# Attention phase: the residual-row loads and the finished-row stores of the first 24 token tiles move from the sync queue to the GpSimd queue

A Trainium2 kernel in raw Bass, reviewed for correctness before it was run.

## The reference

~~~python
import numpy as np
import jax
import jax.numpy as jnp
def _softmax(x, axis=-1):
    return jax.nn.softmax(x, axis=axis)
def _gelu(x):
    return jax.nn.gelu(x, approximate=True)
def _silu(x):
    return jax.nn.silu(x)
def _sigmoid(x):
    return jax.nn.sigmoid(x)
def _layernorm(x, axis=-1, eps=1e-05):
    m = jnp.mean(x, axis=axis, keepdims=True)
    v = jnp.var(x, axis=axis, keepdims=True)
    return (x - m) / jnp.sqrt(v + eps)
def _scatter_add(tgt, idx, src, axis=0):
    return tgt.at[idx].add(src)
def _segment_sum(src, seg, n):
    return jax.ops.segment_sum(src, seg, n)
kernel_name = 'mk_recurrent_d1_jaxref_r4_57ef6a'
def setup_inputs(seed: int=0):
    np.random.seed(seed)
    _w = jnp.asarray
    def _L0_attn_setup():
        import jax, jax.numpy as jnp
        import numpy as np
        import math
        NUM_HEADS = 8
        EMB = 256
        HEAD_DIM = 128
        B, T = (1, 1024)
        def sinusoidal_pe(T, d, dtype=jnp.float32):
            pos = jnp.arange(T, dtype=dtype)[:, None]
            inv_freq = jnp.exp(-math.log(10000.0) * jnp.arange(0, d, 2, dtype=dtype) / d)
            ang = pos * inv_freq[None, :]
            pe = jnp.zeros((T, d), dtype=dtype)
            pe = pe.at[:, 0::2].set(jnp.sin(ang))
            pe = pe.at[:, 1::2].set(jnp.cos(ang))
            return pe
        key = jax.random.key(seed)
        ks = jax.random.split(key, 6)
        s = lambda fan_in: 1.0 / math.sqrt(fan_in)
        x = jax.random.normal(ks[0], (B, T, EMB), dtype=jnp.float32)
        Wq = jax.random.normal(ks[1], (EMB, NUM_HEADS * HEAD_DIM), dtype=jnp.float32) * s(EMB)
        bq = jax.random.normal(ks[2], (NUM_HEADS * HEAD_DIM,), dtype=jnp.float32) * s(EMB)
        Wkv = jax.random.normal(ks[3], (EMB, 2 * HEAD_DIM), dtype=jnp.float32) * s(EMB)
        bkv = jax.random.normal(ks[4], (2 * HEAD_DIM,), dtype=jnp.float32) * s(EMB)
        Wo = jax.random.normal(ks[5], (NUM_HEADS * HEAD_DIM, EMB), dtype=jnp.float32) * s(NUM_HEADS * HEAD_DIM)
        return {'x': x, 'Wq': Wq, 'bq': bq, 'Wkv': Wkv, 'bkv': bkv, 'Wo': Wo}
    _L0_attn_in = _L0_attn_setup()
    def _L0_ffn_setup():
        import jax, jax.numpy as jnp
        import numpy as np
        NEG_INF = -1e+30
        def _moe_forward(x, router_w, router_b, w1, b1, w2, b2, top_k=2):
            B, S, D = x.shape
            E = router_w.shape[1]
            logits = jnp.einsum('bsd,de->bse', x, router_w) + router_b
            top_vals, top_idx = jax.lax.top_k(logits, top_k)
            keep = jax.nn.one_hot(top_idx, E, dtype=logits.dtype).sum(-2) > 0
            sparse_logits = jnp.where(keep, logits, NEG_INF)
            gating = jax.nn.softmax(sparse_logits, axis=-1)
            xf = x.reshape(-1, D)
            gf = gating.reshape(-1, E)
            h = jax.nn.relu(jnp.einsum('td,edh->eth', xf, w1) + b1[:, None, :])
            y = jnp.einsum('eth,ehd->etd', h, w2) + b2[:, None, :]
            out = jnp.einsum('etd,te->td', y, gf)
            return out.reshape(B, S, D)
        key = jax.random.key(seed)
        ks = jax.random.split(key, 5)
        B, S, D, E, H = (2, 512, 256, 8, 1024)
        scale = 0.02
        return {'x': jax.random.normal(ks[0], (B, S, D), dtype=jnp.float32), 'router_w': jax.random.normal(ks[1], (D, E), dtype=jnp.float32) * scale, 'router_b': jnp.zeros((E,), dtype=jnp.float32), 'w1': jax.random.normal(ks[2], (E, D, H), dtype=jnp.float32) * scale, 'b1': jnp.zeros((E, H), dtype=jnp.float32), 'w2': jax.random.normal(ks[3], (E, H, D), dtype=jnp.float32) * scale, 'b2': jnp.zeros((E, D), dtype=jnp.float32)}
    _L0_ffn_in = _L0_ffn_setup()
    _d = {'L0_attn_x': _L0_attn_in['x'], 'L0_attn_Wq': _L0_attn_in['Wq'], 'L0_attn_bq': _L0_attn_in['bq'], 'L0_attn_Wkv': _L0_attn_in['Wkv'], 'L0_attn_bkv': _L0_attn_in['bkv'], 'L0_attn_Wo': _L0_attn_in['Wo'], 'L0_ffn_router_w': _L0_ffn_in['router_w'], 'L0_ffn_router_b': _L0_ffn_in['router_b'], 'L0_ffn_w1': _L0_ffn_in['w1'], 'L0_ffn_b1': _L0_ffn_in['b1'], 'L0_ffn_w2': _L0_ffn_in['w2'], 'L0_ffn_b2': _L0_ffn_in['b2']}
    _x0 = _d['L0_attn_x']
    _d['L0_attn_x'] = jax.random.normal(jax.random.fold_in(jax.random.key(seed), 1), (4, 1024, 256), dtype=_x0.dtype)
    del _x0
    return _d
def reference(L0_attn_x, L0_attn_Wq, L0_attn_bq, L0_attn_Wkv, L0_attn_bkv, L0_attn_Wo, L0_ffn_router_w, L0_ffn_router_b, L0_ffn_w1, L0_ffn_b1, L0_ffn_w2, L0_ffn_b2):
    def _L0_attn_ref(x, Wq, bq, Wkv, bkv, Wo):
        import jax, jax.numpy as jnp
        import numpy as np
        import math
        NUM_HEADS = 8
        EMB = 256
        HEAD_DIM = 128
        B, T = (1, 1024)
        def sinusoidal_pe(T, d, dtype=jnp.float32):
            pos = jnp.arange(T, dtype=dtype)[:, None]
            inv_freq = jnp.exp(-math.log(10000.0) * jnp.arange(0, d, 2, dtype=dtype) / d)
            ang = pos * inv_freq[None, :]
            pe = jnp.zeros((T, d), dtype=dtype)
            pe = pe.at[:, 0::2].set(jnp.sin(ang))
            pe = pe.at[:, 1::2].set(jnp.cos(ang))
            return pe
        Bsz, Tlen, E = x.shape
        q = (x @ Wq + bq).reshape(Bsz, Tlen, NUM_HEADS, HEAD_DIM)
        kv = x @ Wkv + bkv
        k, v = (kv[..., :HEAD_DIM], kv[..., HEAD_DIM:])
        q = jnp.transpose(q, (0, 2, 1, 3))
        pe = sinusoidal_pe(Tlen, HEAD_DIM, x.dtype)
        q = q + pe[None, None, :, :]
        k = k + pe[None, :, :]
        scale = 1.0 / math.sqrt(HEAD_DIM)
        scores = jnp.einsum('bhqd,bkd->bhqk', q, k) * scale
        causal = jnp.tril(jnp.ones((Tlen, Tlen), dtype=bool))
        scores = jnp.where(causal[None, None, :, :], scores, jnp.finfo(scores.dtype).min)
        probs = jax.nn.softmax(scores, axis=-1)
        attn = jnp.einsum('bhqk,bkd->bhqd', probs, v)
        out = jnp.transpose(attn, (0, 2, 1, 3)).reshape(Bsz, Tlen, NUM_HEADS * HEAD_DIM)
        return out @ Wo
    def _L0_ffn_ref(x, router_w, router_b, w1, b1, w2, b2):
        import jax, jax.numpy as jnp
        import numpy as np
        NEG_INF = -1e+30
        def _moe_forward(x, router_w, router_b, w1, b1, w2, b2, top_k=2):
            B, S, D = x.shape
            E = router_w.shape[1]
            logits = jnp.einsum('bsd,de->bse', x, router_w) + router_b
            top_vals, top_idx = jax.lax.top_k(logits, top_k)
            keep = jax.nn.one_hot(top_idx, E, dtype=logits.dtype).sum(-2) > 0
            sparse_logits = jnp.where(keep, logits, NEG_INF)
            gating = jax.nn.softmax(sparse_logits, axis=-1)
            xf = x.reshape(-1, D)
            gf = gating.reshape(-1, E)
            h = jax.nn.relu(jnp.einsum('td,edh->eth', xf, w1) + b1[:, None, :])
            y = jnp.einsum('eth,ehd->etd', h, w2) + b2[:, None, :]
            out = jnp.einsum('etd,te->td', y, gf)
            return out.reshape(B, S, D)
        return _moe_forward(x, router_w, router_b, w1, b1, w2, b2, top_k=2)
    x = L0_attn_x
    xn = _layernorm(x, axis=-1)
    s = _L0_attn_ref(xn, L0_attn_Wq, L0_attn_bq, L0_attn_Wkv, L0_attn_bkv, L0_attn_Wo)
    g = _silu(_L0_ffn_ref(xn, L0_ffn_router_w, L0_ffn_router_b, L0_ffn_w1, L0_ffn_b1, L0_ffn_w2, L0_ffn_b2))
    x = x + s * g
    return x
_drawn_inputs = setup_inputs
def setup_inputs(seed=0):
    import zlib
    import numpy as np
    out = dict(_drawn_inputs(seed))
    spreads = {'L0_ffn_router_b': (0.0, 0.8), 'L0_ffn_b1': (0.0, 0.8), 'L0_ffn_b2': (0.0, 0.8)}
    factors = {'L0_attn_Wq': 5.256,
     'L0_attn_bq': 8.0,
     'L0_attn_Wkv': 3.946,
     'L0_attn_bkv': 8.0,
     'L0_attn_Wo': 3.833,
     'L0_ffn_router_w': 4.453,
     'L0_ffn_w1': 5.74,
     'L0_ffn_w2': 4.607}
    for name, (base, spread) in spreads.items():
        noise = np.random.default_rng([zlib.crc32(name.encode()), seed]).standard_normal(out[name].shape)
        drawn = base * np.exp(spread * noise) if base else spread * noise
        out[name] = jnp.asarray(drawn.astype(out[name].dtype))
    for name, factor in factors.items():
        out[name] = (out[name] * factor).astype(out[name].dtype)
    return out
~~~

## The kernel before

This version passed the check below.

Parts that the change does not touch are left out, as marked.

~~~python
from contextlib import ExitStack
import numpy as np
import concourse.bass as bass
from concourse import mybir
F32, F16, BF16, I32, U32 = (mybir.dt.float32, mybir.dt.float16, mybir.dt.bfloat16, mybir.dt.int32,
                            mybir.dt.uint32)
ALU, ACT, AX = mybir.AluOpType, mybir.ActivationFunctionType, mybir.AxisListType
ds = bass.ds
P = 128
WS = 64.0
EPS = 1e-5
MASKED = -3.0e38
FAR = -3.0e38
LARGEST = 3.4028234e38
BANDED = range(10, 31)
HEADS, HD = 8, 128
BLK = 256
PASSES = ((0, 0), (0, 1), (1, 0))
C_ID, C_MASK, C_UP, C_E = 0, P, 2 * P, 3 * P
def constants(tokens, experts, seq):
    most = tokens // BLK
    pairs, units = tokens // P - 1, 2 * tokens // P + experts - 1
# ... lines 23 to 55 left out
def build(nc, x, wq, bq, wkv, bkv, wo, rw, rb, w1, b1, w2, b2, cst, pe, out):
    NB_, T, D = x.shape
    N = NB_ * T
    NT = N // P
    E, _, H = w1.shape
    DC, HT = D // P, H // P
    QT = T // P
    MOST = N // BLK
    TWIN = N // P - 1
    UNITS = 2 * N // P + E - 1
    NBLK = UNITS - TWIN
    C_TH, C_BL = C_E + E, C_E + E + 2 * MOST
    C_FU = C_BL + UNITS
    C_LN, C_TK = C_FU + NBLK, C_FU + NBLK + P
    C_TRI = C_TK + NT
    TRI = (NT + 1) * E
    CW = C_TRI + NT * E // P * TRI
    SC = float(HD) ** -0.25
    SLOTS = UNITS * P
    W1, W2 = DC * H, HT * D
    WE = 2 * W1 + 2 * W2
    B_Q, B_K = E * HT, E * HT + HEADS
    PIECES = 8
    FIRST = 2 * PIECES
    assert D == 256 and HD == P and BLK == 2 * P and T == 1024 and H == 1024 and E == 8
    xf = x.rearrange("b t d -> (b t) d").rearrange("(n p) d -> p n d", p=P)
    of = out.rearrange("b t d -> (b t) d").rearrange("(n p) d -> p n d", p=P)
    xp_d = nc.dram_tensor("xn_split", (N, 2 * D), F16, kind="Internal").ap()
    xp_v = xp_d.rearrange("(n p) d -> p n d", p=P)
    rows_d = nc.dram_tensor("expert_rows", (SLOTS, 2 * D), F16, kind="Internal").ap()
    y_d = nc.dram_tensor("expert_outputs", (SLOTS, D), F32, kind="Internal").ap()
    y_v = y_d.rearrange("(k p) d -> p k d", p=P)
    xT_d = nc.dram_tensor("xn_turned", (NB_ - 1, P, QT * 2 * DC * P), F16, kind="Internal").ap()
    kq_d = nc.dram_tensor("first_kq", (P, 4, 512), F32, kind="Internal").ap()
    wo_d = nc.dram_tensor("wo_split", (P, 2, HEADS, D), F16, kind="Internal").ap()
    kv_d = nc.dram_tensor("later_kv", (NB_ - 1, 2, P, 2, T), F16, kind="Internal").ap()
    def tensors(ctx):
        def pb(name, shape, dt):
            return ctx.enter_context(nc.psum_tensor(name, shape, dt))
        def sem(name):
            return ctx.enter_context(nc.semaphore(name))
# ... lines 97 to 138 left out
    wl = [whole.enter_context(nc.semaphore(f"w_loaded{i}")) for i in range(2)]
    ws_, wh_, wd_ = (whole.enter_context(nc.semaphore(s)) for s in ("w_scaled", "w_high", "w_done"))
    who_ = whole.enter_context(nc.semaphore("who_known"))
    own_ = whole.enter_context(nc.semaphore("owners_known"))
    wh0_ = whole.enter_context(nc.semaphore("first_w_high"))
    gx_ = [whole.enter_context(nc.semaphore(f"x_gathered{i}")) for i in range(4)]
    st_ = [whole.enter_context(nc.semaphore(f"x_kept{i}")) for i in range(4)]
    xs_ = whole.enter_context(nc.semaphore("xn_stored"))
    y_o = [whole.enter_context(nc.semaphore(f"y_stored{i}")) for i in range(3)]
    xk_ = whole.enter_context(nc.semaphore("xT_kept"))
    wk_ = whole.enter_context(nc.semaphore("wo_kept"))
    ld = [whole.enter_context(nc.semaphore(f"rows_in{i}")) for i in range(3)]
    pe_, kqs_, kql_, kqt_, kqa_, kqb_ = (whole.enter_context(nc.semaphore(s)) for s in (
        "positions_in", "kq_stored", "kq_loaded", "kq_positions", "kq_hi", "kq_lo"))
    eu_ = whole.enter_context(nc.semaphore("e_up"))
    kvp_, kvc_, kvh_, kvb_ = (whole.enter_context(nc.semaphore(s)) for s in (
        "kv_projected", "kv_copied", "kv_hi", "kv_lo"))
    kvs_ = [whole.enter_context(nc.semaphore(f"kv_stored{i}")) for i in range(3)]
    KV = (("K", 1, 0), ("K", 1, 1), ("K", 2, 0), ("V", 1, 0), ("K", 2, 1), ("K", 3, 0),
          ("K", 3, 1), ("V", 1, 1), ("V", 2, 0), ("V", 2, 1), ("V", 3, 0), ("V", 3, 1))
    KV_STORE = tuple(0 if r < 3 else 1 if r < 11 else 2 for r in range(len(KV)))
    AHEAD = 8
    WQ, WO = E * PIECES, E * PIECES + 4
    ALL = WO + 4
# ... lines 163 to 172 left out
    PLAIN = TWIN - (NBLK - TWIN)
    ORDER = list(range(PLAIN)) + [b for j in range(NBLK - TWIN) for b in (PLAIN + j, TWIN + j)]
# ... lines 175 to 177 left out
    FLOW = [m for n in range(NBLK) for m in units_of(n)]
# ... lines 179 to 247 left out
GROUPS = ((7,), (6, 0), (5, 1), (4, 2), (3,))
BUF = (0, 1, 0, 1, 2)
BACK = (3, 3, 2, 2, 5)
PAIRS = (3, 0, 2, 1)
GROUP_OF = {u: (i, sum(w + 1 for w in g[:g.index(u)]) * P) for i, g in enumerate(GROUPS) for u in g}
TURNED_ORDER = (1, 3, 0, 2, 4)
BLOCKS = tuple(sum(u + 1 for u in g) for g in GROUPS)
GROUP_AT = {i: sum(2 * BLOCKS[g] for g in TURNED_ORDER[:x]) for x, i in enumerate(TURNED_ORDER)}
TURNED_AT = {(u, c): GROUP_AT[i] + c * BLOCKS[i] + o // P for u, (i, o) in GROUP_OF.items() for c in range(2)}
# ... lines 257 to 283 left out
def routing(v, ctx, sem, psU, psY):
    T, QT, D, DC, E, NT, NBLK, UNITS, MOST, TWIN = (v[k] for k in ("T", "QT", "D", "DC", "E", "NT", "NBLK", "UNITS", "MOST", "TWIN"))
    SC, HT, PIECES, CW, C_TH, C_BL, C_FU, C_LN, C_TK, C_TRI, TRI = (v[k] for k in ("SC", "HT", "PIECES", "CW", "C_TH", "C_BL", "C_FU", "C_LN", "C_TK", "C_TRI", "TRI"))
    pos, who, gate, blk_e, bias, id16, idb, maskb, pe_sb = (v[k] for k in (
        "pos", "who", "gate", "blk_e", "bias", "id16", "idb", "maskb", "pe_sb"))
    xf, xp_v, xT_d, xTb_next, xs_, wh0_, halves = (v[k] for k in ("xf", "xp_v", "xT_d", "xTb_next", "xs_", "wh0_", "halves"))
    kq_d, kqs_, wq, wkv, wkv_p, pe_ = (v[k] for k in ("kq_d", "kqs_", "wq", "wkv", "wkv_p", "pe_"))
    bq, bkv, rw, rb, w1, b1, w2, cst, pe = (v[k] for k in ("bq", "bkv", "rw", "rb", "w1", "b1", "w2", "cst", "pe"))
    COLS, PER, HALF = 2 * NT, 8, NT // 2
    CHUNKS, TWOS, LOADS = COLS // PER, NT // 2, 8
    BY_POOL = (0, 2, 4, 6)
    BY_DMA = (1, 3, 5, 7, 9, 11)
    BY_PE = tuple(p for p in range(TWOS) if p not in BY_DMA)
    OUT_DVE = (TWOS - 3, TWOS - 1)
    PARTS = NT * E // P
    ROWS = E * HT + HEADS + 2
# ... lines 300 to 750 left out
    def on_sync(eng):
        for g in range(LOADS):
            eng.dma_start(x_all[:, 4 * g:4 * g + 4, :], xf[:, 4 * g:4 * g + 4, :]).then_inc(s_x[g], 16)
        eng.wait_ge(s_x[5], 16)
        eng.dma_start(w_raw[0][:, 0:4, :].rearrange("p (c g) n -> p c (g n)", c=DC), w1[0].rearrange("(c p) n -> p c n", p=P)).then_inc(s_w[0], 16)
# ... lines 756 to 784 left out
def experts(v, ctx, sem, psU, psY):
# ... lines 786 to 789 left out
    FIRST = v["FIRST"]
# ... lines 791 to 793 left out
    KQ_AT = {NBLK - 10 + 2 * r: r for r in range(4)}
    KV, KV_STORE, kv_f, kv_o, kv_d = (v[k] for k in ("KV", "KV_STORE", "kv_f", "kv_o", "kv_d"))
    kvp_, kvc_, kvh_, kvb_, kvs_ = (v[k] for k in ("kvp_", "kvc_", "kvh_", "kvb_", "kvs_"))
    KV_AT = {2 + r: r for r in range(len(KV))}
    R, U, PAIR = 2 * P, 6, HT // 2
# ... lines 799 to 1009 left out
def front(nc, v):
    with ExitStack() as ctx:
        def sem(name):
            return ctx.enter_context(nc.semaphore(name))
        psU = [ctx.enter_context(nc.psum_tensor(f"psU{i}", [P, 2, 2 * P], F32)) for i in range(6)]
        psY = [ctx.enter_context(nc.psum_tensor(f"psY{i}", [P, 2, 2 * P], F32)) for i in range(2)]
# ... lines 1016 to 1037 left out
def attention(nc, v):
    T, QT, D, DC, E, NT, NBLK, UNITS = (v[k] for k in ("T", "QT", "D", "DC", "E", "NT", "NBLK", "UNITS"))
    SC, HT, B_Q, B_K, W1, W2, WE, PIECES = (v[k] for k in ("SC", "HT", "B_Q", "B_K", "W1", "W2", "WE", "PIECES"))
    pos, gate, bias, idb, maskb, pe_sb = (v[k] for k in ("pos", "gate", "bias", "idb", "maskb", "pe_sb"))
    wkv_p, xT_d, y_d, xf, of, wq_p = (v[k] for k in ("wkv_p", "xT_d", "y_d", "xf", "of", "wq_late"))
    NH = 4 * HEADS
    TILES = NT - QT
    LAST = 5 * NH
    jobs = Jobs(NH)
    B_V, X_PARTS = B_K + 1, 8
    LEAD = HEADS + 1
    ENDING = [TILES + 2 * j + i for j in PAIRS for i in range(2)]
    with ExitStack() as ctx:
        area = Arena(nc, v["early"].at)
        def pb(name, shape, dt):
            return ctx.enter_context(nc.psum_tensor("b_" + name, shape, dt))
        def sem(name):
            return ctx.enter_context(nc.semaphore("b_" + name))
# ... lines 1056 to 1058 left out
        vp = [sb(f"vp{i}", [P, 2, QT, HD], F16) for i in range(2)]
        xr = [sb(f"x_row{i}", [P, D], F32) for i in range(3)]
        xTb = [v["xTb_next"], sb("xTb_other", [P, QT, 2 * DC, P], F16)]
        wo_p = sb("wo", [P, 2, HEADS, D], F16)
        q_at = area.at
        kp = [v["kp0"], sb("kp1", [P, 2, T], F16)]
        Q = [v["Q0"]] + [sb(f"Q{i}", [P, 2, T], F16) for i in range(1, 3)]
# ... lines 1066 to 1074 left out
        GD = sb("G_last", [P, QT, D], F32)
# ... lines 1076 to 1095 left out
        yl = [sem(f"y_in{i}") for i in range(3)]
        xq = [sem(f"x_in{i}") for i in range(3)]
        xo = [sem(f"x_out{i}") for i in range(3)]
        u0_, f_, th_, G_, ot_, oa_, xf_, fo_, fl_, wol = map(sem, (
            "f_first", "f_whole", "f_tanh", "f_gated", "o_gated", "o_added", "x_last_in", "last_out", "last_pair_out", "wo_in"))
        block = ctx.enter_context(nc.Block())
# ... lines 1102 to 1108 left out
        def _(eng):
# ... lines 1110 to 1194 left out
            def rows_out(j, h0, h1):
                ob = outs[(NH // HEADS - 1) % many]
                for i in (2 * j, 2 * j + 1):
                    dst = row_bank[j][:, (i % 2) * D:(i % 2 + 1) * D]
# ... lines 1199 to 1203 left out
                if h1 == HEADS:
                    mm.then_inc(ob_, 1)
            for n in range(NH):
                for i in range(5):
                    k = 5 * n + i
# ... lines 1209 to 1223 left out
            eng.wait_ge(ex_, LAST - 2)
            eng.wait_ge(al_, 2 * (NH - 2))
            rows_out(0, 0, HEADS - 2)
            o_tile(TILES - 1)
            eng.wait_ge(ex_, LAST - 1)
            eng.wait_ge(al_, 2 * (NH - 1))
            rows_out(0, HEADS - 2, HEADS - 1)
            rows_out(3, 0, HEADS - 1)
            values(NH - 1, 0)
            values(NH - 1, 1)
            rows_out(2, 0, HEADS - 1)
            eng.wait_ge(al_, 2 * (NH - 1) + 1)
            for s in (0, 1):
                rows_out(PAIRS[s], HEADS - 1, HEADS)
            values(NH - 1, 2)
            values(NH - 1, 3)
            rows_out(1, 0, HEADS - 1)
            eng.wait_ge(al_, 2 * NH)
            for s in (2, 3):
                rows_out(PAIRS[s], HEADS - 1, HEADS)
        @block.scalar
        def _(eng):
# ... lines 1246 to 1250 left out
                    i, o, w = wide(u)
                    at = 2 * (k % 4) + x
                    a = eng.activation(pr[k % 3][:, o:o + w], psS[BUF[i]][:, :, :].rearrange("p a n -> p (a n)")[:, o:o + w], ACT.Exp,
                                       bias=nmax[:, at:at + 1], scale=-1.0 if k // 5 in BANDED else 1.0, accum_out=rsum[:, at:at + 1])
                a.then_inc(ex_, 1)
            def o_high(n, half):
                if n >= 2 * HEADS and n % HEADS == 0 and half == 0:
                    eng.wait_ge(om_, n - HEADS)
                eng.wait_ge(pv_, 4 * n + 2 * half + 2)
                eng.activation(o_half(n, half, 0), o_bank[half], ACT.Identity, bias=bias[:, B_V:B_V + 1]).then_inc(ah_, 1)
            def job_high(q):
                kind, m, j = jobs.order[q]
                bank = job_bank[jobs.bank[q]]
                if kind == "V":
                    eng.wait_ge(jm_, q + 1)
                    eng.activation(vp[m % many][:, 0, 4 * j:4 * j + 4, :], bank.rearrange("p (t n) -> p t n", n=P),
                                   ACT.Copy, scale=1.0 / WS).then_inc(jh_, 1)
                else:
                    dst, col = (kp[m % many], B_K) if kind == "K" else (Q[m % 3], B_Q + m % HEADS)
                    eng.wait_ge(jp_, jobs.turned(q))
                    eng.activation(dst[:, 0, j * 512:(j + 1) * 512], bank, ACT.Identity,
                                   bias=bias[:, col:col + 1]).then_inc(jh_, 1)
            def high(k):
                eng.wait_ge(rc_, k + 1)
                if k >= 4:
                    eng.wait_ge(tph[k % 4], landed(k - 4))
                for x, u in enumerate(GROUPS[k % 5]):
                    _, o, w = wide(u)
                    at = 2 * (k % 4) + x
                    a = eng.activation(ph[k % 4][:, o:o + w], pr[k % 3][:, o:o + w], ACT.Copy, scale=rrec[:, at:at + 1])
                a.then_inc(ha_, 1)
            def weigh(c):
                s = c
                eng.wait_ge(yl[s % 3], 32 * (s // 3 + 1))
                if s >= 2:
                    eng.wait_ge(G_, s - 1)
                eng.activation(fb[s % 2][:, :], yg[s % 3][:, 0, :], ACT.Copy, scale=gate[:, 0, c:c + 1]).then_inc(u0_, 1)
            def next_x(b, part):
                if b >= 2 and part == 0:
                    eng.wait_ge(jm_, jobs.count("Q", HEADS * (b - 1) - 1))
                eng.dma_start(xTb[b % 2][:, part, :, :].rearrange("p h n -> p (h n)"),
                              xT_d[b - 1][:, part * 2 * DC * P:(part + 1) * 2 * DC * P]).then_inc(xl[b % 2], 16)
            def next_k(b, part):
                if part == 0:
                    for j, s in enumerate(v["kvs_"]):
                        eng.wait_ge(s, 16 * v["KV_STORE"].count(j))
                at = slice(part * 2 * P, (part + 1) * 2 * P)
                eng.dma_start(kp[b % many][:, :, at], v["kv_d"][b - 1, 0, :, :, at]).then_inc(kl_, 16)
            def tanh(c):
                s = c
                eng.wait_ge(f_, s + 1)
                eng.activation(thb[s % 2][:, :], fb[s % 2][:, :], ACT.Tanh, scale=0.5).then_inc(th_, 1)
            for k in range(LAST + 2):
                n, i = k // 5, k % 5
                if k - 1 in jobs.at:
                    job_high(jobs.at[k - 1])
                if k < LAST:
                    expo(k)
                    if n and i in (2, 4):
                        o_high(n - 1, i // 4)
                if 1 <= k <= LAST:
                    high(k - 1)
                if k < LAST and i in (1, 3) and n % HEADS < 4 and n + HEADS < NH:
                    next_x(n // HEADS + 1, n % HEADS * 2 + i // 2)
                if k < LAST and i in (1, 3) and n % HEADS in (4, 5) and n // HEADS + 1 < NH // HEADS:
                    next_k(n // HEADS + 1, n % HEADS * 2 - 8 + i // 2)
                if k < LAST and n >= LEAD:
                    if i == 1:
                        weigh(n - LEAD)
                    if i == 3:
                        tanh(n - LEAD)
            weigh(TILES - 1)
            tanh(TILES - 1)
            eng.wait_ge(ye_, 32 * QT)
            for x, c in enumerate(ENDING):
                eng.activation(ye[:, x, 0, :], ye[:, x, 0, :], ACT.Copy, scale=gate[:, 0, c:c + 1]).then_inc(ue_, 1)
            for x in range(QT):
                eng.wait_ge(fe_, x + 1)
                eng.activation(ye[:, x, 1, :], ye[:, x, 0, :], ACT.Tanh, scale=0.5).then_inc(te_, 1)
            for half in range(2):
                o_high(NH - 1, half)
        @block.vector
        def _(eng):
            def maxima(k):
                eng.wait_ge(sc_, k + 1)
                for x, u in enumerate(GROUPS[k % 5]):
                    i, o, w = wide(u)
                    at = 2 * (k % 4) + x
                    s = psS[BUF[i]][:, :, :].rearrange("p a n -> p (a n)")[:, o:o + w]
                    if k // 5 in BANDED:
                        a = eng.tensor_tensor_reduce(s, s, band[:, T - w:T], -1.0, LARGEST, ALU.add, ALU.min, nmax[:, at:at + 1])
                    else:
                        a = eng.tensor_reduce(nmax[:, at:at + 1], s, AX.X, ALU.max, negate=True)
                a.then_inc(mx_, 1)
            def job_positions(q):
                kind, m, j = jobs.order[q]
                if kind != "V":
                    bank = job_bank[jobs.bank[q]]
                    eng.wait_ge(jm_, q + 1)
                    eng.scalar_tensor_tensor(bank, bank, SC / WS, pe_sb[:, j * 512:(j + 1) * 512],
                                             ALU.mult, ALU.add).then_inc(jp_, 1)
            def job_low(q):
                kind, m, j = jobs.order[q]
                bank = job_bank[jobs.bank[q]]
                eng.wait_ge(jh_, q + 1)
                if kind == "V":
                    sl = slice(4 * j, 4 * j + 4)
                    eng.scalar_tensor_tensor(vp[m % many][:, 1, sl, :], bank.rearrange("p (t n) -> p t n", n=P), 1.0 / WS,
                                             vp[m % many][:, 0, sl, :], ALU.mult, ALU.subtract).then_inc(jl_, 1)
                else:
                    dst, col = (kp[m % many], B_K) if kind == "K" else (Q[m % 3], B_Q + m % HEADS)
                    sl = slice(j * 512, (j + 1) * 512)
                    eng.scalar_tensor_tensor(dst[:, 1, sl], bank, bias[:, col:col + 1], dst[:, 0, sl],
                                             ALU.add, ALU.subtract).then_inc(jl_, 1)
            def reciprocals(k):
                eng.wait_ge(ex_, k + 1)
                at = slice(2 * (k % 4), 2 * (k % 4) + len(GROUPS[k % 5]))
                eng.reciprocal(rrec[:, at], rsum[:, at]).then_inc(rc_, 1)
            def low(k):
                eng.wait_ge(ha_, k + 1)
                if k >= 4:
                    eng.wait_ge(tpl[k % 4], landed(k - 4))
                first = T
                for x, u in enumerate(GROUPS[k % 5]):
                    _, o, w = wide(u)
                    at = 2 * (k % 4) + x
                    a = eng.scalar_tensor_tensor(ph[k % 4][:, first + o:first + o + w], pr[k % 3][:, o:o + w], rrec[:, at:at + 1],
                                                 ph[k % 4][:, o:o + w], ALU.mult, ALU.subtract)
                a.then_inc(lo_, 1)
            def o_low(n, half):
                eng.wait_ge(ah_, 2 * n + half + 1)
                eng.scalar_tensor_tensor(o_half(n, half, 1), o_bank[half], bias[:, B_V:B_V + 1], o_half(n, half, 0),
                                         ALU.add, ALU.subtract).then_inc(al_, 1)
            def whole_f(c):
                s = c
                eng.wait_ge(u0_, s + 1)
                eng.scalar_tensor_tensor(fb[s % 2][:, :], yg[s % 3][:, 1, :], gate[:, 1, c:c + 1], fb[s % 2][:, :],
                                         ALU.mult, ALU.add).then_inc(f_, 1)
            def gated(c):
                s = c
                eng.wait_ge(th_, s + 1)
                if c >= 2:
                    eng.wait_ge(oa_, c - 1)
                eng.scalar_tensor_tensor(Gb[c % 2][:, :], thb[s % 2][:, :], 1.0, fb[s % 2][:, :], ALU.add, ALU.mult).then_inc(G_, 1)
            def o_gated(c):
                g = Gb[c % 2][:, :]
                eng.wait_ge(G_, c + 1)
                eng.wait_ge(om_, c + 1)
                eng.scalar_tensor_tensor(g, psJ[:, 0:D], 0.5 / WS, g, ALU.mult, ALU.mult).then_inc(ot_, 1)
            for k in range(LAST + 2):
                n, i = k // 5, k % 5
                if i == 0 and n >= HEADS + 2:
                    o_gated(n - HEADS - 2)
                if k - 1 in jobs.at:
                    job_positions(jobs.at[k - 1])
                if k == 5 * BANDED[0]:
                    eng.wait_ge(bd_, 2)
                if k < LAST:
                    maxima(k)
                if 1 <= k <= LAST:
                    reciprocals(k - 1)
                if 6 <= k <= LAST and (k - 1) % 5 in (2, 4):
                    o_low((k - 1) // 5 - 1, (k - 1) % 5 // 4)
                if k - 1 in jobs.at:
                    job_low(jobs.at[k - 1])
                if k >= 2:
                    low(k - 2)
                if k < LAST and n >= LEAD:
                    if i == 2:
                        whole_f(n - LEAD)
                    if i == 4:
                        gated(n - LEAD)
            def closing(s):
                j = PAIRS[s]
                g = GD[:, 2 * j:2 * j + 2, :].rearrange("p i d -> p (i d)")
                eng.wait_ge(ob_, s + 1)
                eng.wait_ge(GE_, 2 * s + 2)
                eng.scalar_tensor_tensor(g, row_bank[j], 0.5 / WS, g, ALU.mult, ALU.mult).then_inc(of_, 1)
            whole_f(TILES - 1)
            gated(TILES - 1)
            o_gated(TILES - 1)
            for x, c in enumerate(ENDING):
                eng.wait_ge(ue_, x + 1)
                eng.scalar_tensor_tensor(ye[:, x, 0, :], ye[:, x, 1, :], gate[:, 1, c:c + 1], ye[:, x, 0, :],
                                         ALU.mult, ALU.add).then_inc(fe_, 1)
            for x, c in enumerate(ENDING):
                eng.wait_ge(te_, x + 1)
                eng.scalar_tensor_tensor(GD[:, c - TILES, :], ye[:, x, 1, :], 1.0, ye[:, x, 0, :], ALU.add, ALU.mult).then_inc(GE_, 1)
            o_low(NH - 1, 0)
            closing(0)
            closing(1)
            o_low(NH - 1, 1)
            closing(2)
            closing(3)
            j = PAIRS[3]
            eng.wait_ge(xf_, 16)
            eng.wait_ge(of_, 4)
            eng.tensor_tensor(fin[:, 2 * j:2 * j + 2, :], GD[:, 2 * j:2 * j + 2, :], fin[:, 2 * j:2 * j + 2, :], ALU.add).then_inc(fl_, 1)
        @block.gpsimd
        def _(eng):
            def fetch(c):
                s = c
                if s >= 3:
                    eng.wait_ge(f_, s - 2)
                for i in range(2):
                    eng.indirect_dma_start(yg[s % 3][:, i, :], None, y_d, bass.IndirectOffsetOnAxis(ap=pos[:, i, c:c + 1], axis=0)
                                           ).then_inc(yl[s % 3], 16)
            LAST_FETCHES = {n: (n - NH + 9,) for n in range(NH - 9, NH - 5)} | {NH - 2: (4, 5), NH - 1: (6, 7)}
            def fetch_last(n):
                eng.wait_ge(jm_, jobs.count("Q", NH - HEADS - 1 if n < NH - 2 else NH - 1))
                for x in LAST_FETCHES[n]:
                    for i in range(2):
                        eng.indirect_dma_start(ye[:, x, i, :], None, y_d, bass.IndirectOffsetOnAxis(ap=pos[:, i, ENDING[x]:ENDING[x] + 1], axis=0)
                                               ).then_inc(ye_, 16)
            def added(c):
                eng.wait_ge(ot_, c + 1)
                eng.wait_ge(xq[c % 3], 16 * (c // 3 + 1))
                eng.tensor_tensor(xr[c % 3][:, :], Gb[c % 2][:, :], xr[c % 3][:, :], ALU.add).then_inc(oa_, 1)
            eng.memset(band[:, 0:T - P], 0.0).then_inc(bd_, 1)
            eng.tensor_copy(band[:, T - P:T], maskb[:, :]).then_inc(bd_, 1)
            for i, o in enumerate(v["y_o"]):
                eng.wait_ge(o, 16 * len(range(i, NBLK, 3)))
            for k in range(LAST + 3):
                n, i = k // 5, k % 5
                if i == 1 and n >= HEADS + 2:
                    added(n - HEADS - 2)
                if i == 3 and LEAD <= n + 1 < NH:
                    fetch(n + 1 - LEAD)
                if i == 4 and n in LAST_FETCHES:
                    fetch_last(n)
            fetch(TILES - 1)
            added(TILES - 1)
            eng.wait_ge(xf_, 16)
            for s in range(3):
                j = PAIRS[s]
                eng.wait_ge(of_, s + 1)
                eng.tensor_tensor(fin[:, 2 * j:2 * j + 2, :], GD[:, 2 * j:2 * j + 2, :], fin[:, 2 * j:2 * j + 2, :],
                                  ALU.add).then_inc(fo_, 1)
        @block.sync
        def _(eng):
            def turn_hi(k):
                i, n = k % 5, k // 5
                eng.wait_ge(ha_, k + 1)
                if n:
                    eng.wait_ge(pv_, 4 * (n - 1) + (1, 2, 3, 4, 4)[i])
                at, blocks = GROUP_AT[i], BLOCKS[i]
                eng.dma_start_transpose(pT[:, at:at + blocks, :], ph[k % 4][:, 0:blocks * P]).then_inc(tph[k % 4], 16)
            def turn_lo(k):
                i = k % 5
                eng.wait_ge(lo_, k + 1)
                at, blocks = GROUP_AT[i] + BLOCKS[i], BLOCKS[i]
                eng.dma_start_transpose(pT[:, at:at + blocks, :], ph[k % 4][:, T:T + blocks * P]).then_inc(tpl[k % 4], 16)
            def next_v(b, a):
                for j, s in enumerate(v["kvs_"]):
                    eng.wait_ge(s, 16 * v["KV_STORE"].count(j))
                eng.dma_start_transpose(vp[b % many][:, a], v["kv_d"][b - 1, 1, :, a, :]).then_inc(vl_, 16)
            def stored(c):
                eng.wait_ge(oa_, c + 1)
                eng.dma_start(of[:, c, :], xr[c % 3][:, :]).then_inc(xo[c % 3], 16)
            def inputs(c):
                if c >= 3:
                    eng.wait_ge(xo[c % 3], 16 * (c // 3))
                eng.dma_start(xr[c % 3][:, :], xf[:, c, :]).then_inc(xq[c % 3], 16)
            eng.wait_ge(v["wk_"], 64)
            eng.dma_start(wo_p[:, :, :, :], v["wo_d"]).then_inc(wol, 16)
            for i, o in enumerate(v["y_o"]):
                eng.wait_ge(o, 16 * len(range(i, NBLK, 3)))
            for k in range(LAST + 2):
                n, i = k // 5, k % 5
                if 1 <= k <= LAST:
                    turn_hi(k - 1)
                    turn_lo(k - 1)
                if i == 0 and n % HEADS in (5, 6) and n // HEADS + 1 < NH // HEADS:
                    next_v(n // HEADS + 1, n % HEADS - 5)
                if i == 1 and n >= HEADS + 1:
                    inputs(n - HEADS - 1)
                if i == 3 and n >= HEADS + 2:
                    stored(n - HEADS - 2)
            eng.wait_ge(sc_, LAST)
            eng.dma_start(fin[:, :, :], xf[:, TILES:, :]).then_inc(xf_, 16)
            for c in (TILES - 2, TILES - 1):
                stored(c)
            for s in range(4):
                j = PAIRS[s]
                if s < 3:
                    eng.wait_ge(fo_, s + 1)
                else:
                    eng.wait_ge(fl_, 1)
                eng.dma_start(of[:, TILES + 2 * j:TILES + 2 * j + 2, :], fin[:, 2 * j:2 * j + 2, :]).then_inc(xf_, 16)
            eng.wait_ge(xf_, 80)
            for i in range(3):
                eng.wait_ge(xo[i], 16 * len(range(i, TILES, 3)))
_INS = ["L0_attn_x", "L0_attn_Wq", "L0_attn_bq", "L0_attn_Wkv", "L0_attn_bkv", "L0_attn_Wo", "L0_ffn_router_w",
        "L0_ffn_router_b", "L0_ffn_w1", "L0_ffn_b1", "L0_ffn_w2", "L0_ffn_b2"]
def kernel(**inputs):
    import concourse.bacc as _bacc
    from concourse.bass_utils import run_bass_kernel_spmd as _run
    nc = _bacc.Bacc("TRN2", target_bir_lowering=False, num_devices=1)
    arrays, args = {}, []
    def given(name, a):
        arrays[name] = a
        args.append(nc.dram_tensor(name, a.shape, mybir.dt.from_np(a.dtype), kind="ExternalInput").ap())
    for name in _INS:
        given(f"in_{name}", np.ascontiguousarray(inputs[name]))
    shape = tuple(inputs["L0_attn_x"].shape)
    for name, a in zip(("tables", "positions"), constants(shape[0] * shape[1], inputs["L0_ffn_w1"].shape[0], shape[1])):
        given(name, a)
    args.append(nc.dram_tensor("out", shape, F32, kind="ExternalOutput").ap())
    build(nc, *args)
    r = _run(nc, [arrays], core_ids=[0])
    return r.results[0]["out"]
~~~

## The change

The residual rows `xr` are loaded, added to and stored once per token tile. The add already runs on GpSimd, so the change issues the load (`inputs`) and the store (`stored`) from that queue too, with the store directly behind `added`. The sync queue is left with the transposes of the probabilities, which no longer sit behind waits for the output path. The three-slot rotation of `xr` and its semaphores `xq`, `xo` and `oa_` stay as they were.

~~~diff
--- before.py
+++ after.py
@@ -1447,8 +1447,15 @@
             eng.wait_ge(of_, 4)
             eng.tensor_tensor(fin[:, 2 * j:2 * j + 2, :], GD[:, 2 * j:2 * j + 2, :], fin[:, 2 * j:2 * j + 2, :], ALU.add).then_inc(fl_, 1)
         @block.gpsimd
         def _(eng):
+            def stored(c):
+                eng.wait_ge(oa_, c + 1)
+                eng.dma_start(of[:, c, :], xr[c % 3][:, :]).then_inc(xo[c % 3], 16)
+            def inputs(c):
+                if c >= 3:
+                    eng.wait_ge(xo[c % 3], 16 * (c // 3))
+                eng.dma_start(xr[c % 3][:, :], xf[:, c, :]).then_inc(xq[c % 3], 16)
             def fetch(c):
                 s = c
                 if s >= 3:
                     eng.wait_ge(f_, s - 2)
@@ -1473,14 +1480,18 @@
             for k in range(LAST + 3):
                 n, i = k // 5, k % 5
                 if i == 1 and n >= HEADS + 2:
                     added(n - HEADS - 2)
+                    stored(n - HEADS - 2)
+                if i == 2 and HEADS + 1 <= n < NH:
+                    inputs(n - HEADS - 1)
                 if i == 3 and LEAD <= n + 1 < NH:
                     fetch(n + 1 - LEAD)
                 if i == 4 and n in LAST_FETCHES:
                     fetch_last(n)
             fetch(TILES - 1)
             added(TILES - 1)
+            stored(TILES - 1)
             eng.wait_ge(xf_, 16)
             for s in range(3):
                 j = PAIRS[s]
                 eng.wait_ge(of_, s + 1)
@@ -1503,15 +1514,8 @@
             def next_v(b, a):
                 for j, s in enumerate(v["kvs_"]):
                     eng.wait_ge(s, 16 * v["KV_STORE"].count(j))
                 eng.dma_start_transpose(vp[b % many][:, a], v["kv_d"][b - 1, 1, :, a, :]).then_inc(vl_, 16)
-            def stored(c):
-                eng.wait_ge(oa_, c + 1)
-                eng.dma_start(of[:, c, :], xr[c % 3][:, :]).then_inc(xo[c % 3], 16)
-            def inputs(c):
-                if c >= 3:
-                    eng.wait_ge(xo[c % 3], 16 * (c // 3))
-                eng.dma_start(xr[c % 3][:, :], xf[:, c, :]).then_inc(xq[c % 3], 16)
             eng.wait_ge(v["wk_"], 64)
             eng.dma_start(wo_p[:, :, :, :], v["wo_d"]).then_inc(wol, 16)
             for i, o in enumerate(v["y_o"]):
                 eng.wait_ge(o, 16 * len(range(i, NBLK, 3)))
@@ -1521,16 +1525,10 @@
                     turn_hi(k - 1)
                     turn_lo(k - 1)
                 if i == 0 and n % HEADS in (5, 6) and n // HEADS + 1 < NH // HEADS:
                     next_v(n // HEADS + 1, n % HEADS - 5)
-                if i == 1 and n >= HEADS + 1:
-                    inputs(n - HEADS - 1)
-                if i == 3 and n >= HEADS + 2:
-                    stored(n - HEADS - 2)
             eng.wait_ge(sc_, LAST)
             eng.dma_start(fin[:, :, :], xf[:, TILES:, :]).then_inc(xf_, 16)
-            for c in (TILES - 2, TILES - 1):
-                stored(c)
             for s in range(4):
                 j = PAIRS[s]
                 if s < 3:
                     eng.wait_ge(fo_, s + 1)
~~~

## The check

The check is the build for the chip, then a run in the instruction-level simulator with its race detector on. The run must end, and the outputs must be finite and agree with the reference within bounds. The ways it can end:

A. it passes
B. a data race: two accesses to the same memory (SBUF, PSUM or DRAM) that nothing orders, a PSUM bank conflict among them
C. a semaphore race: a wait that different increments can meet, or an increment or clear that is not ordered with a wait and can change what the wait sees
D. deadlock or hang: instructions wait on each other for ever, whether the build finds the cycle, the simulator stops, or the run times out
E. NaN or inf turns up in an output or on the way
F. wrong values: finite, but they differ from the reference by more than the check allows
G. a read of memory that was never written or still holds another tile's data, or an access out of bounds
H. the build refuses the kernel: no space, an operand or instruction that the hardware rules do not allow, or a check of the builder such as low-precision accumulation
I. the chip stops the program with an error

## The review, before the run

Sizes: N = 4096, NT = 32, QT = 8, so `TILES = NT - QT` = 24. HEADS = 8, `NH = 4 * HEADS` = 32 and `LAST = 5 * NH` = 160. Tiles c = 0..23 each need one `inputs`, one `added` and one `stored`.

**Counts, old code.** Sync ran `range(LAST + 2)`, so k reached 161, which is n = 32, i = 1. `if i == 1 and n >= HEADS + 1` gave n = 9..32, so `inputs(0..23)`. `stored` ran for c = 0..21 in the loop and for 22 and 23 after it. Every tile was covered.

**Counts, new code.**
- `added` and `stored` at i = 1, n = 10..32 give c = 0..22. The tail adds `added(TILES - 1)` and `stored(TILES - 1)`, so 24 of each.
- `if i == 2 and HEADS + 1 <= n < NH` gives n = 9..31, so `inputs(0..22)`. That is 23 loads.
- The loop runs to k = 162, which is n = 32, i = 2. That is the trip that would issue `inputs(23)`, but `n < NH` excludes it.
- The tail is `fetch(TILES - 1)`, `added(TILES - 1)`, `stored(TILES - 1)`. It has no `inputs(TILES - 1)`, and the sync copy was deleted.

**Effect.** `added(23)` waits `xq[c % 3]` at `16 * (c // 3 + 1)`, which is `xq[2] >= 128`. The increments come from c = 2, 5, 8, 11, 14, 17 and 20: seven loads, 112. The old version reached exactly 128 with c = 23, so no omitted line supplies the remainder.

GpSimd stops there. `stored(23)` and the three closing adds that raise `fo_` never run. Sync loads `fin`, then waits for ever at `eng.wait_ge(fo_, s + 1)` with s = 0. Vector does not depend on tile 23's add: `gated(23)` needs only `oa_ >= 22`. It therefore finishes and frees nothing. This is the unsatisfiable semaphore wait that the Trainium skill's page on debugging hangs lists first among causes.

**Could something fail earlier?**
- Slot reuse: `inputs(c)` waits `xo[c % 3] >= 16 * (c // 3)`, so `stored(c - 3)` has landed. That store was issued two n-steps earlier on the same queue, so no cycle arises.
- `stored(c)` waits `oa_ >= c + 1`, raised by the `added(c)` just ahead of it. It is a same-queue completion wait and is safe.
- `xq[i]` and `xo[i]` each have one DMA in flight at a time. `inputs(c + 3)` follows `stored(c)`, which follows `added(c)`, which waited for `inputs(c)`. No wait can be met by the wrong load.
- `added(c)` needs `ot_` from `o_gated(c)` on Vector at the same n, i = 0. The later `fetch(c + 2)` already sat behind it before the change, so no new cross-engine cycle appears.
- Stores go to disjoint `of[:, c, :]` rows. Shapes and dtypes are unchanged, and a plain F32 copy is legal from GpSimd.
- `fin` is still gated by `sc_ >= LAST`.
- `inputs(0)` now issues almost at once, since GpSimd has waited only for `y_o` by then. Sync had also waited for `wk_` and had been paced by the transposes. If `xr[0]` overlaid a front-phase staging buffer with a store still in flight, a data race could show first. The arena layout is not visible, so a small chance remains.

Numerics are untouched.

The least trustworthy place is the bound `HEADS + 1 <= n < NH` together with the tail that has no matching load.

Chances: A 2%, B 4%, C 1%, D 90%, E 0.5%, F 1%, G 1%, H 0.5%, I 0%.

Forecast: D

## The result

The version deadlocked.

~~~text
DeadlockException: Deadlock detected!
simulate(): machine quiescent with 6 timeline(s) still parked — deadlock:
  core 0 I-32162: parked on SemWait { wait: SyncWait { sync_type: semaphore, id: 238, ant_name: Some("b_x_in2"), wait_mode: sem_ge_imm, wait_value: Some(128), wait_reg: None }, receive_overhead_ns: 35 }
  core 0 I-32164: parked on DeviceAcquire { device: Engine { engine: Pool, component: WAIT_STAGE }, role: OTHER, parts: DeviceParts { mask: 65535, mode: 0 } }
  core 0 I-33001: parked on SemWait { wait: SyncWait { sync_type: semaphore, id: 249, ant_name: Some("b_last_out"), wait_mode: sem_ge_imm, wait_value: Some(1), wait_reg: None }, receive_overhead_ns: 0 }
  core 0 I-33018: parked on SemWait { wait: SyncWait { sync_type: semaphore, id: 97, ant_name: Some("barrier_Pool_Activation_PE_DVE_SP_release"), wait_mode: sem_ge_imm, wait_value: Some(1), wait_reg: None }, receive_overhead_ns: 4 }
  core 0 I-33020: parked on SemWait { wait: SyncWait { sync_type: semaphore, id: 97, ant_name: Some("barrier_Pool_Activation_PE_DVE_SP_release"), wait_mode: sem_ge_imm, wait_value: Some(1), wait_reg: None }, receive_overhead_ns: 12 }
  core 0 I-33022: parked on SemWait { wait: SyncWait { sync_type: semaphore, id: 97, ant_name: Some("barrier_Pool_Activation_PE_DVE_SP_release"), wait_mode: sem_ge_imm, wait_value: Some(1), wait_reg: None }, receive_overhead_ns: 11 }
  Core 0: PL is stuck at I-32162 (TensorTensor, kernel.py:1475): b_x_in2 (Sem238) is 112 and must be >= 128. Everything found on this core that adds to it has run; PL I-32093 (DMACopy, kernel.py:1457) is the last in program order.
  Core 0: DVE is stuck at I-33022 (EventSemaphore, just after kernel.py:1448): barrier_Pool_Activation_PE_DVE_SP_release (Sem97) is 0 and must be >= 1. PL I-33027 (EventSemaphore) would add 4, but comes 9 instructions after I-32162, where PL is stuck.
  Core 0: SP is stuck at I-33001 (DMACopy, kernel.py:1537): b_last_out (Sem249) is 0 and must be >= 1. PL I-32167 (TensorTensor, kernel.py:1498) would add 1, but comes 3 instructions after I-32162, where PL is stuck; 2 more instructions would add to it.
  Core 0: ACT is stuck at I-33018 (EventSemaphore, just after kernel.py:1260): barrier_Pool_Activation_PE_DVE_SP_release (Sem97) is 0 and must be >= 1. PL I-33027 (EventSemaphore) would add 4, but comes 9 instructions after I-32162, where PL is stuck.
[cut]
~~~

## The repair

A later version passed the same check. Against the failing version:

~~~diff
--- before.py
+++ after.py
@@ -1476,19 +1476,19 @@
             eng.memset(band[:, 0:T - P], 0.0).then_inc(bd_, 1)
             eng.tensor_copy(band[:, T - P:T], maskb[:, :]).then_inc(bd_, 1)
             for i, o in enumerate(v["y_o"]):
                 eng.wait_ge(o, 16 * len(range(i, NBLK, 3)))
             for k in range(LAST + 3):
                 n, i = k // 5, k % 5
                 if i == 1 and n >= HEADS + 2:
                     added(n - HEADS - 2)
                     stored(n - HEADS - 2)
-                if i == 2 and HEADS + 1 <= n < NH:
+                if i == 2 and n >= HEADS + 1:
                     inputs(n - HEADS - 1)
                 if i == 3 and LEAD <= n + 1 < NH:
                     fetch(n + 1 - LEAD)
                 if i == 4 and n in LAST_FETCHES:
                     fetch_last(n)
             fetch(TILES - 1)
             added(TILES - 1)
             stored(TILES - 1)
             eng.wait_ge(xf_, 16)
~~~

## Why

The fault is one missing load. `added(c)` on GpSimd waits for residual row `c` with `eng.wait_ge(xq[c % 3], 16 * (c // 3 + 1))`. The only instruction that raises `xq` is the `dma_start` in `inputs(c)`, which adds 16. With `TILES` = 24, `added` runs for c = 0..23, so `inputs` must too.

The failing version calls `inputs` in one place, under `if i == 2 and HEADS + 1 <= n < NH:`. With HEADS = 8 and NH = 32, n runs from 9 to 31. `inputs(n - HEADS - 1)` is therefore called for c = 0..22, which is 23 loads. The loop `for k in range(LAST + 3)` ends at k = 162, and 162 = 5 · 32 + 2. That trip is n = 32, i = 2, where c would be 23, and `n < NH` rejects it. The GpSimd tail is `fetch(TILES - 1)`, `added(TILES - 1)`, `stored(TILES - 1)`, with no load. The deleted sync line had no upper bound on n (`if i == 1 and n >= HEADS + 1`) and reached n = 32 at k = 161.

The message follows by arithmetic. `xq[2]` is named `b_x_in2`. Its loads are c = 2, 5, 8, 11, 14, 17 and 20, seven times 16, or 112. A wait for 128 on `xq[2]` means c // 3 = 7 and c % 3 = 2, so the stuck add is `added(23)`. The tool reports "b_x_in2 (Sem238) is 112 and must be >= 128" and "Everything found on this core that adds to it has run".

In code order, GpSimd's `added(TILES - 1)` stands before its three closing adds, which raise `fo_`. On sync, `eng.wait_ge(fo_, s + 1)` with s = 0 stands in the closing store loop, after the load of `fin`.
- GpSimd waits for a load that no engine's program contains.
- Sync waits for GpSimd's first closing add, which the tool places 3 instructions after the stuck one ("b_last_out (Sem249) is 0 and must be >= 1").
- Vector and Scalar have finished and wait at the end barrier, whose release comes 9 instructions after the stuck one.

There is no cycle. One wait can never be met, and the rest queue behind it.

The repair changes only the guard, to `if i == 2 and n >= HEADS + 1:`. Only n = 32 is added, because the loop stops at k = 162. That trip issues `inputs(23)`. Its own wait is `xo[2] >= 16 * 7`, or 112, supplied by the stores of tiles 2 to 20 in that slot, all issued earlier on the same queue. `xq[2]` then reaches 128, and `added(23)` reads a row that has really been loaded. This cures the fault rather than silencing the check, and the repaired version passed.

The other moved lines were not at fault. `stored` covers 0..22 in the loop and 23 in the tail, and the repair leaves it unchanged.

The evidence does not say which instruction I-32164, parked behind the stuck add, is. It does not name the engine of I-33020. It also says nothing of whether the move saves time.

## On a chip

It would hang a chip as well: the load is absent from every engine's program, so the semaphore could never reach 128 and the run would end in a timeout. This rests on the code and on the Trainium skill's page "Debugging Trainium Hangs", which names unsatisfiable semaphore waits as a cause of hangs; a chip run is not run.

## The review in hindsight

The review was right. The deciding step was to count the calls of each moved helper over the new loop, separately from the others: "That is 23 loads", set against 24 of `added` and `stored`. It then found the one trip where the last load could have been issued (k = 162, n = 32, i = 2) and the condition that excludes it. Its value of 112 against 128 on `xq[2]`, and sync stopping at `fo_` with s = 0, both match the tool's lines.

It left a small chance of a data race from `inputs(0)` being issued earlier, because the memory layout of `xr` was not visible. No race was reported before the deadlock. The repaired version also issues `inputs(0)` from GpSimd on the same trip and passed with the race detector on, so that suspicion did not come true under the check.

## What to carry to other kernels

When loads, their consumer and their stores move to another engine's loop, list the tile numbers each helper is called with, using the new loop's range, guards and tail, and check that the lists match. A guard copied from a neighbouring call, or a last call made outside the loop, can drop exactly one trip. For a rotating semaphore, compare the total of its increments with the largest value waited for in each slot: here 7 · 16 = 112 against 128 showed without a run that one wait could never be met.
